# A change to a kernel

A Trainium2 kernel in raw Bass. Each change is traced through the code before it is run; then its result is given, and at the end why.

## The kernel

This version passes the check below. Parts that the changes do not touch are left out, as marked.

~~~python
import concourse.bass as bass
from concourse import mybir
from contextlib import ExitStack
P = 128
D = 48
TJ = 4
CHUNK = P * TJ
CH = 4
GROUP = CH * CHUNK
RING = 2 * CH
NODE_BLOCKS = 7
SEARCH_BLOCK = 256
SEARCH_STEP = 9
SEARCH_RING = 11
SEARCH_OWN = 8
# ... lines 16 to 35 stand in the diff
        self.turn = turn + k // RING
        self.n = turn * RING + k
        self.pair = self.slot // 2
        self.at_pair_start = self.slot % 2 == 0
        self.fixed = isinstance(self.n, int)
def by_chunks(stages, count):
    in_steps([(lag, lambda n, stage=stage: stage(Chunk(0, n))) for lag, stage in stages], count)
def in_steps(stages, count):
    for step in range(count + max(lag for lag, _ in stages)):
        for lag, stage in stages:
            if lag <= step < count + lag:
                stage(step - lag)
def build(nc, x_in, src_in, dst_in, dst_prev_in, ea0_in, ea3_in, bound_in, w_in,
# ... lines 49 to 56 left out
    B = N // P
    E = dst_in.shape[0]
    EC = E // P
# ... lines 60 to 62 left out
    GROUPS = E // GROUP
    TURNS = GROUPS // 2
    NCH = src_in.shape[1]
    STREAM = NCH * CHUNK // QUADS
    DUOS = -(-NCH // 2)
    HALVES = GROUPS
    NQ = B // NODE_BLOCKS
    HID = L0_W1.shape[1]
    PICKS = stream_picks(NCH)
# ... lines 72 to 75 left out
    SPAN = PICK_SPAN
    PICK_GROUPS = -(-B // SPAN)
# ... lines 78 to 89 left out
    widths = [D, D + 1, D, D]
# ... lines 91 to 101 left out
    with ctx:
# ... lines 103 to 106 left out
        def over(first, stop, name, shape, dt):
            need = mybir.dt.size(dt)
            for n in shape[1:]:
                need *= n
            assert place_of[first] + need <= place_of[stop]
            return nc.alloc_sbuf_tensor_at(name, shape, dt, offset=place_of[first], align_bytes=32)
# ... lines 113 to 124 left out
        ident = sb("ident", [P, P])
# ... lines 126 to 128 left out
        w2_0 = sb("w2_0", [P, D])
        w2_3 = sb("w2_3", [P, HID])
        w3_3 = sb("w3_3", [P, D])
# ... lines 132 to 137 left out
        b1_0 = sb("b1_0", [P, 1])
        b1_3 = sb("b1_3", [P, 1])
        b2_3 = sb("b2_3", [P, 1])
# ... lines 141 to 146 left out
        e_dst = sb("e_dst", [P, EC], i32)
        e_prev = sb("e_prev", [P, EC], i32)
        e_w = sb("e_w", [P, EC])
        e_all = sb("e_all", [P, 3 * EC])
# ... lines 151 to 153 left out
        pick_id_i = sb("pick_id_i", [P, SPAN + PICK_GROUPS], i32)
        pick_id = sb("pick_id", [P, SPAN + PICK_GROUPS])
# ... lines 156 to 170 left out
        idx = sb("idx", [P, NCH, TJ], i32)
        idx4 = e_dst[:, :].rearrange("p (n j) -> p n j", j=TJ)
        G = sb("G", [P, RING, TJ, 112])
        G4 = G[:, :, :, :].rearrange("p a b c -> p (a b c)")[:, 0:RING * TJ * WIDE]\
            .rearrange("p (a j w) -> p a j w", j=TJ, w=WIDE)
        K = sb("K", [P, RING, CHUNK])
        H1 = sb("H1", [P, 4, CHUNK])
        block_more = K[:, 0:2, :].bitcast(i32).rearrange("p a (i e) -> p (a i) e", e=SEARCH_BLOCK)
        S = sb("S", [P, 4, CHUNK])
        S_duo = S[:, :, :].rearrange("p (a i) n -> p a (i n)", a=2)
        O = sb("O", [P, RING, TJ * WIDE])
        mask_f = sb("mask_f", [P, RING // 2, 2 * CHUNK])
        mask_h = mask_f[:, :, :].bitcast(bf16)
        ex = sb("ex", [P, EC // TJ, TJ])
        R = sb("R", [P, 2, NODE_BLOCKS, WIDE])
        u = sb("u", [P, 2, NODE_BLOCKS, D])
        u2 = sb("u2", [P, 2, NODE_BLOCKS, D])
# ... lines 188 to 199 stand in the diff
        pick_x, pick_s, pick_t = (pick_work[:, i, :, :] for i in range(3))
        pT_duo = ctx.enter_context(nc.psum_tensor("pT", [P, 2, CHUNK], f32))
        pT = [pT_duo[:, i, :] for i in range(2)]
        pEven = ctx.enter_context(nc.psum_tensor("pEven", [P, 2, CHUNK], f32))
        pOdd = ctx.enter_context(nc.psum_tensor("pOdd", [P, 2, CHUNK], f32))
        pRows = ctx.enter_context(nc.psum_tensor("pRows", [P, 2, CHUNK], f32))
# ... lines 206 to 214 stand in the diff
        before = pH2[0][:, 0:NODE_BLOCKS * WIDE].rearrange("p (b w) -> p b w", w=WIDE)
        span_id = pH2[0][:, NODE_BLOCKS * WIDE:NODE_BLOCKS * WIDE + PICK_GROUPS]
        edge_span_id = {l: [bank[:, SPAN * D:SPAN * D + PICK_GROUPS] for bank in edge_sum[l]] for l in (0, 3)}
        assert SPAN * D + PICK_GROUPS <= CHUNK
# ... lines 219 to 270 left out
        def per_layer(name, layers=(0, 1, 2, 3)):
            return {l: sem(f"{name}{l}") for l in layers}
# ... lines 273 to 275 left out
        MLP = (0, 3)
# ... lines 277 to 283 left out
        weighted = per_layer("weighted", (1,))
        transposed = per_layer("transposed", MLP)
        src_copied = per_layer("src_copied", MLP)
# ... lines 287 to 290 left out
        picks_marked = per_layer("picks_marked", STREAMED)
        picks_summed = per_layer("picks_summed", STREAMED)
        picks_placed = per_layer("picks_placed", (1,))
        turned_out = per_layer("turned_out", STREAMED)
        stream_mask_in = [sem(f"stream_mask_in{i}") for i in range(2)]
        dst_spread = per_layer("dst_spread", MLP)
        hidden1 = per_layer("hidden1_", MLP)
        relu1 = per_layer("relu1_", MLP)
# ... lines 299 to 304 stand in the diff
        half_stored = [sem(f"half_stored{i}") for i in range(2)]
        KROWS = {0: 128, 3: 112}
        FIRST_DUO = {1: 0, 2: 2}
        SPLIT_BEFORE = {0: 0, 1: 1, 2: 1 + NQ, 3: 2 + NQ}
        EDGE_PICKS_BEFORE = {0: 0, 3: len(EDGE_PICKS[0])}
        def edge_pick_at(l, n):
            return EDGE_PICKS[l].index(n) if n in EDGE_PICKS[l] else None
        def edge_row_count(l, i):
            return 16 * (i // 2 + 1 + (sum(k % 2 == i % 2 for k in range(len(EDGE_PICKS[0]))) if l == 3 else 0))
        def gathers_of(l, n):
            if l in MLP and n in EDGE_PICKS[l]:
                return [j for j in range(TJ) if j != PICK_COLUMN]
            picked = l in STREAMED and n in PICKS and n // 2 >= FIRST_DUO[l]
            return [j for j in range(TJ) if not (picked and j == PICK_COLUMN)]
# ... lines 319 to 324 stand in the diff
        def column(v):
            return v.rearrange("(h o) -> h o", o=1)
        def on_all(v):
            return v.rearrange("(o d) -> o d", o=1).to_broadcast([P, D])
        weight_loads = [
# ... lines 330 to 333 left out
            (w2_0[:, :], L0_W2), (w2_3[:, :], L3_W2), (w3_3[:, :], L3_W3),
            (wq[0:D, 0, 1, :], thetaT_in), (wq[D + 1:2 * D + 1, 1, 1, :], thetaT_in),
            (phi2[0:D, 0, :], phiT_in), (phi2[D + 1:2 * D + 1, 1, :], phiT_in),
            (b1_0[:, :], column(L0_b1)), (b1_3[:, :], column(L3_b1)), (b2_3[:, :], column(L3_b2)),
# ... lines 338 to 341 left out
        first_view = first_rows[0:E, :].rearrange("(n p j) d -> n p j d", p=P, j=TJ)
        block = ctx.enter_context(nc.Block())
        @block.sync
        def _(sp):
# ... lines 346 to 352 left out
            sp.dma_start(e_dst[:, :], dst_in.rearrange("(p c) -> p c", p=P)).then_inc(edges_in, 16)
            sp.dma_start(e_prev[:, :], dst_prev_in.rearrange("(p c) -> p c", p=P)).then_inc(edges_in, 16)
            sp.dma_start(pick_i[:, 0, :], pick_rows_in.rearrange("(p i) -> p i", p=P)).then_inc(pick_in, 16)
            sp.dma_start(pick_i[:, 1, :], pick_cols_in).then_inc(pick_in, 16)
            def store_h(v, q):
                sp.wait_ge(h_made[v], q + 1)
                bs = slice(q * NODE_BLOCKS, (q + 1) * NODE_BLOCKS)
                sp.dma_start(table[v].rearrange("(p b) d -> p b d", p=P)[:, bs, :],
                             h[:, bs, 0:widths[v]]).then_inc(h_stored[v], 16)
# ... lines 362 to 366 left out
            for l in range(4):
# ... lines 368 to 372 left out
                def load_masks(half, l=l):
                    if half >= HALVES:
                        return
                    if half >= 2:
                        sp.wait_ge(scanned[l], CH // 2 * (half - 1))
                    cols = CH * QUAD * TJ
                    mrow, rows = (decay_row, mask_f) if l == 1 else (restart_row, mask_h)
                    by_stream = mrow[0:QUADS * STREAM].rearrange("(a e) -> a e", a=QUADS)
                    first, stop = half * cols, min((half + 1) * cols, STREAM)
# ... lines 382 to 395 left out
                def store_half(half, l=l, rows_view=rows_view):
                    sp.wait_ge(turned_out[l], half + 1)
                    first, chunks = half % 2 * CH, range(half * CH, min((half + 1) * CH, NCH))
                    sp.dma_start(rows_view[chunks.start:chunks.stop, :, :].rearrange("c p w -> p c w"),
                                 O[:, first:first + len(chunks), 0:TJ * WIDE]).then_inc(half_stored[half % 2], 16)
                def load(c, l=l):
# ... lines 402 to 405 left out
                    pair = slice(c.slot, c.slot + 2)
                    edges = bass.ds(c.n * CHUNK, 2 * CHUNK)
                    if l in MLP:
                        if not first_turn:
                            sp.wait_ge(transposed[l], done)
                        for i in range(2):
                            sp.dma_start(G[:, c.slot + i, :, 64:112],
                                         first_view[bass.ds(c.n + i, 1), :, :, :].rearrange("o p j d -> (o p) j d"))\
                              .then_inc(first_in[c.pair], 16)
                        if not first_turn:
                            sp.wait_ge(hidden1[l], done)
                        ks = K[:, pair, :].rearrange("k c n -> k (c n)")
                        if l == 0:
                            sp.dma_start(ks[48:64, :], ea0_in[0:16, edges]).then_inc(ea_in[c.pair], 16)
                            sp.dma_start(ks[112:128, :], ea0_in[16:32, edges]).then_inc(ea_in[c.pair], 16)
                        else:
                            sp.dma_start(ks[48:64, :], ea3_in[:, edges]).then_inc(ea_in[c.pair], 16)
                    if not first_turn:
                        sp.wait_ge(scanned[l], done)
                    sp.dma_start(mask_h[:, c.pair, 0:2 * CHUNK],
# ... lines 426 to 432 stand in the diff
                            sp.wait_ge(edges_marked, EDGE_PICKS_BEFORE[l] + k - 1)
                        row = (FIRST_PICK[l] + k) * P
                        sp.dma_start(mask_f[:, 2 * (k % 2), CHUNK:CHUNK + P],
                                     pick_row[row:row + P].rearrange("(o n) -> o n", o=1).to_broadcast([P, P]))\
                          .then_inc(edge_row_in[k % 2], 16)
# ... lines 438 to 444 stand in the diff
                if l == 2:
                    sp.wait_ge(picks_marked[1], DUOS)
# ... lines 447 to 457 left out
                else:
                    by_chunks([(RING, store), (0, load), (0, load_edge_rows)], NCH)
                if l in STREAMED:
                    for half in range(2):
                        sp.wait_ge(half_stored[half], 16 * TURNS * l)
                    for a in range(QUADS - 1):
                        end_row = (NCH - 1) * CHUNK + (a + 1) * QUAD * TJ - 1
                        sp.dma_start(tail[:, a, :], prefix[l][end_row:end_row + 1, :].to_broadcast([P, WIDE]))\
                          .then_inc(tails_in, 16)
# ... lines 467 to 472 stand in the diff
                    for a in range(QUADS):
                        sp.dma_start(e_w[a * QUAD:(a + 1) * QUAD, :].rearrange("r (g p) -> r g p", p=QUAD),
                                     ex_row[a * STREAM:a * STREAM + E // QUADS].rearrange("(g r p) -> r g p", r=QUAD, p=QUAD))\
                          .then_inc(ex_in, 16)
                if l == 1:
                    for q in range(NQ):
                        sp.wait_ge(hq_copied, 4 * q + 4)
                        bs = slice(q * NODE_BLOCKS, (q + 1) * NODE_BLOCKS)
# ... lines 481 to 485 left out
            for q in range(NQ):
                sp.wait_ge(out_made, q + 1)
                bs = slice(q * NODE_BLOCKS, (q + 1) * NODE_BLOCKS)
                sp.dma_start(out.rearrange("(p b) d -> p b d", p=P)[:, bs, :], x[:, bs, :]).then_inc(out_stored, 16)
            sp.wait_ge(out_stored, 16 * NQ)
            for stored in rows_stored + half_stored:
                sp.wait_ge(stored, 16 * TURNS * 2)
# ... lines 493 to 498 left out
        def _(pool):
            pool.iota(node_id_i[:, :], pattern=[[1, B + 1]], base=-1, channel_multiplier=B).then_inc(node_id_set, 1)
            pool.iota(pick_id_i[:, 0:SPAN], pattern=[[1, SPAN]], base=0, channel_multiplier=0).then_inc(node_id_set, 1)
            pool.iota(pick_id_i[:, SPAN:SPAN + PICK_GROUPS], pattern=[[1, PICK_GROUPS]], base=0,
                      channel_multiplier=PICK_GROUPS).then_inc(node_id_set, 1)
            pool.memset(ident[:, :], 0.0).then_inc(ident_set, 1)
# ... lines 505 to 525 left out
            for l in range(4):
# ... lines 527 to 533 left out
                for n in range(NCH):
                    slot = n % RING
# ... lines 536 to 543 left out
                    if l in STREAMED and n >= RING and n % 2 == 0:
                        pool.wait_ge(scanned[l], (n - RING) // 2 + 1)
                    rows, at = (G, idx) if l in MLP else (G4, idx4)
                    for j in gathers_of(l, n):
                        pool.indirect_dma_start(rows[:, slot, j, 0:widths[l]], None, table[l],
                                                bass.IndirectOffsetOnAxis(ap=at[:, n, j:j + 1], axis=0))\
                            .then_inc(gathered[slot], 16)
# ... lines 551 to 553 left out
                if l in MLP:
                    for stored in rows_stored:
                        pool.wait_ge(stored, 16 * TURNS * layers_stored)
                else:
                    for stored in half_stored:
                        pool.wait_ge(stored, 16 * TURNS * layers_stored)
# ... lines 560 to 574 left out
        def _(act):
# ... lines 576 to 608 left out
            act.dma_start(e_w[:, :], w_in.rearrange("(p c) -> p c", p=P)).then_inc(w_edge_in, 16)
            act.wait_ge(wq_zeroed, 2)
            for part, data in weight_loads:
                act.dma_start(part, data).then_inc(weights_in, 16)
# ... lines 613 to 628 left out
            act.activation(e_max[:, :], e_w[:, :], ACT.Exp).then_inc(ex_made, 1)
# ... lines 630 to 634 left out
            def copy_hT(q):
# ... lines 636 to 638 left out
                act.activation(K[0:2 * (D + 1), q % 2, 0:CHUNK - P], pT[q % 2][0:2 * (D + 1), 0:CHUNK - P], ACT.Copy)
                act.activation(K[0:D + 1, q % 2, CHUNK - P:CHUNK], pT[q % 2][0:D + 1, CHUNK - P:CHUNK], ACT.Copy)\
                   .then_inc(hT_copied, 1)
            def copy_products(q):
                bs = slice(q * NODE_BLOCKS, (q + 1) * NODE_BLOCKS)
                for i, (first, stop) in enumerate(PAIRED):
                    act.wait_ge(hq_made, 2 * q + i + 1)
                    made = pQ[i][q % 2][:, 0:(stop - first) * 2 * D].rearrange("p (b k d) -> p b k d", k=2, d=D)
                    act.activation(hq[:, bs, :][:, first:stop, :], made[:, :, 0, :], ACT.Copy).then_inc(hq_copied, 1)
                    act.activation(h[:, q * NODE_BLOCKS + first:q * NODE_BLOCKS + stop, 0:D], made[:, :, 1, :], ACT.Copy)\
                       .then_inc(hq_copied, 1)
            for l in range(4):
                def copy_src(c, l=l):
                    act.wait_ge(transposed[l], c.n + 1)
                    if not (c.fixed and c.n < RING):
                        act.wait_ge(hidden1[l], c.n - (RING - 1))
# ... lines 655 to 663 stand in the diff
                    act.activation(H1[:, c.slot % 4, :], bank[:, :], ACT.Relu, bias=b1_3[:, :])\
# ... lines 665 to 672 stand in the diff
                    if d == 0:
                        act.wait_ge(ex_turned, 1)
                    act.wait_ge(picks_placed[l], d + 1)
                    for n in chunks_of(d):
                        for j in range(TJ):
                            picked = j not in gathers_of(l, n)
                            g = G4[:, n % RING, j, 0:D + (0 if picked else 1)]
                            last = act.activation(g, g, ACT.Copy, scale=ex[:, n, j:j + 1])
                            if picked:
# ... lines 682 to 694 stand in the diff
                    in_steps([(0, weight_rows)], DUOS)
                v = l + 1
# ... lines 697 to 711 left out
        def _(pe):
# ... lines 713 to 715 left out
            def multiply_h():
                pe.wait_ge(wq_made, 1)
                pe.wait_ge(scanned[1], DUOS)
                for q in range(NQ):
# ... lines 720 to 733 left out
                    for i, (first, stop) in enumerate(PAIRED):
                        for k in range(first, stop, 2):
                            n = min(2, stop - k)
                            last = pe.matmul(pQ[i][q % 2][:, (k - first) * 2 * D:(k - first + n) * 2 * D],
# ... lines 738 to 740 left out
                        last.then_inc(hq_made, 1)
# ... lines 742 to 745 left out
            def add_group(out, rows_of, g):
                first, stop = g * SPAN, min((g + 1) * SPAN, B)
                for part in (h_high, h_low):
                    last = pe.matmul(out[:, 0:(stop - first) * D], rows_of[:, g, :],
                                     part[:, first:stop, :].rearrange("p b d -> p (b d)"),
                                     start=False, stop=g == PICK_GROUPS - 1 and part is h_low)
                return last
# ... lines 753 to 755 left out
            def add_rows(d, g):
                for k in range(len(picks_of(d))):
                    last = add_group(pick_sum[d % 2][:, k, :], onehot[:, d % 2 * 2 + k, :, :], g)
                return last
            def sum_picks(l):
                first = FIRST_DUO[l]
                if l == 1:
                    pe.wait_ge(picks_marked[l], 2)
                    for g in range(PICK_GROUPS):
                        pe.wait_ge(split_made, SPLIT_BEFORE[l] + -(-min((g + 1) * SPAN, B) // NODE_BLOCKS))
                        for d in range(2):
                            if g == 0:
                                hide_unchosen_of(d)
                            last = add_rows(d, g)
                    last.then_inc(picks_summed[l], 2)
                    first = 2
                else:
                    pe.wait_ge(split_made, SPLIT_BEFORE[l] + 1)
                for d in range(first, DUOS):
                    pe.wait_ge(picks_marked[l], d + 1 - FIRST_DUO[l])
                    hide_unchosen_of(d)
                    for g in range(PICK_GROUPS):
                        last = add_rows(d, g)
                    last.then_inc(picks_summed[l], 1)
            for l in range(4):
# ... lines 781 to 786 left out
                def transpose_rows(c, l=l, rows_T=rows_T):
                    pe.wait_ge(gathered[c.slot], gathered_by(l, c))
                    if c.at_pair_start:
                        pe.wait_ge(first_in[c.pair], ((0 if l == 0 else TURNS) + c.turn + 1) * 32)
                    if not (c.fixed and c.n < 2):
                        pe.wait_ge(dst_spread[l], c.n - 1)
                        pe.wait_ge(src_copied[l], c.n - 1)
                    o = pT[c.slot % 2][:, :].rearrange("k (p j) -> k p j", j=TJ)
                    for j in range(TJ):
                        last = pe.transpose(o[0:rows_T, :, j], G[:, c.slot, j, 0:rows_T], ident[:, :])
                    last.then_inc(transposed[l], 1)
                def layer_1(c, l=l):
                    pe.wait_ge(src_copied[l], c.n + 1)
# ... lines 800 to 832 stand in the diff
                        if k == 0:
                            pe.wait_ge(edges_marked, EDGE_PICKS_BEFORE[l] + i + 1)
# ... lines 835 to 845 stand in the diff
            own = [0]
            def link(ins):
                own[0] += 1
                ins.then_inc(vector_done, 1)
                dve.wait_ge(vector_done, own[0])
# ... lines 851 to 860 left out
            link(dve.memset(K[:, RING - 1, CHUNK - 1:CHUNK], 0.0))
            link(dve.memset(S[:, 3, CHUNK - 1:CHUNK], 0.0))
            def over_features(v):
                return v.rearrange("p (b o) -> p b o", o=1).to_broadcast([P, NODE_BLOCKS, D])
            def layernorm(v, q):
                bs = slice(q * NODE_BLOCKS, (q + 1) * NODE_BLOCKS)
# ... lines 867 to 872 left out
            def finish_norm(v, q):
# ... lines 874 to 877 left out
                dve.scalar_tensor_tensor(h[:, bs, 0:D], u[:, s, :, :], 0.0, over_features(ns[:, s, 3, :]),
                                         ALU.max, ALU.mult).then_inc(h_made[v], 1)
# ... lines 880 to 903 left out
            for g in range(STEPS):
# ... lines 905 to 913 left out
                if g == STEPS - 1:
                    dve.wait_ge(edges_in, 32)
                    link(dve.tensor_tensor(e_start[:, :], e_dst[:, :], e_prev[:, :], ALU.not_equal))
                    dve.tensor_scalar(e_half[:, :], e_start[:, :], -1.0, 1.0, ALU.mult, ALU.add).then_inc(same_made, 1)
                    dve.tensor_scalar(e_half2[:, :], e_start[:, :], -BIG, None, ALU.mult).then_inc(same_made, 1)
# ... lines 919 to 950 left out
            dve.tensor_scalar(minus_big[:, :], ident[:, :], -BIG, None, ALU.mult).then_inc(ident_done, 1)
# ... lines 952 to 967 left out
            dve.scalar_tensor_tensor(pick_s[:, 0, :], pick_s[:, 0, :], float(PICK_GROUPS), pick_t[:, 0, :],
                                     ALU.mult, ALU.add).then_inc(pick_made, 1)
# ... lines 970 to 989 left out
            dve.tensor_tensor(e_tmp[:, :], e_w[:, :], e_max[:, :], ALU.subtract).then_inc(ex_arg_made, 1)
# ... lines 991 to 993 left out
            dve.tensor_scalar(e_w[:, :], e_w[:, :], 0.0, None, ALU.min).then_inc(ex_arg_made, 1)
            dve.wait_ge(ex_made, 2)
            link(dve.tensor_scalar(e_start[:, :], e_start[:, :], -1.0, 1.0, ALU.mult, ALU.add))
            dve.tensor_tensor(e_max[:, :], e_max[:, :], e_start[:, :], ALU.mult).then_inc(decay_made, 1)
# ... lines 998 to 1000 left out
            for l in range(4):
                def mask_of(c, rows):
                    k = c.slot % 2
                    return mask_h[rows, c.pair, k * CHUNK:(k + 1) * CHUNK]
                def spread_dst(c, l=l):
                    if c.at_pair_start:
                        dve.wait_ge(mask_in[c.pair], ((0 if l == 0 else TURNS) + c.turn + 1) * 16)
                    dve.wait_ge(transposed[l], c.n + 1)
                    if not (c.fixed and c.n == 0):
                        dve.wait_ge(dst_spread[l], c.n)
                    if not (c.fixed and c.n < RING):
                        dve.wait_ge(hidden1[l], c.n - (RING - 1))
                    r = slice(64, 64 + D)
                    dve.tensor_tensor_scan(K[r, c.slot, :], mask_of(c, r), pT[c.slot % 2][r, :],
                                           K[r, (c.slot - 1) % RING, CHUNK - 1:CHUNK], ALU.mult, ALU.add)\
                       .then_inc(dst_spread[l], 1)
                def place_edge_pick(c, l=l):
                    i = edge_pick_at(l, c.n + RING)
                    if i is None:
                        return
                    dve.wait_ge(edges_summed, EDGE_PICKS_BEFORE[l] + i + 1)
                    out = edge_sum[l][i % len(edge_sum[l])]
# ... lines 1023 to 1048 stand in the diff
                def by_row(v):
                    return v.rearrange("q (j b f) -> q b j f", j=TJ, f=QUAD)
                def mark_picks(d, l=l):
                    if d >= DUOS:
                        return
                    turn = (DUOS // PICK_RING if l == 2 else 0) + d // PICK_RING
                    if l == 2 and d % PICK_RING < FIRST_DUO[2]:
                        turn -= 1
                    dve.wait_ge(pick_row_in[d % PICK_RING], (turn + 1) * 16)
                    k = len(picks_of(d))
                    row = mask_f[:, d % PICK_RING, CHUNK:CHUNK + k * P].rearrange("p (k o n) -> p k o n", k=k, o=1)
                    dve.tensor_tensor(onehot[:, d % 2 * 2:d % 2 * 2 + k, :, :],
                                      row.to_broadcast([P, k, PICK_GROUPS, P]),
                                      span_id.rearrange("p (k g o) -> p k g o", k=1, o=1)
                                      .to_broadcast([P, k, PICK_GROUPS, P]), ALU.is_equal).then_inc(picks_marked[l], 1)
                def place_picks(d, l=l):
# ... lines 1065 to 1068 left out
                    k, slot = len(picks), PICKS[picks[0]] % RING
                    last = dve.tensor_reduce(G4[:, slot:slot + k, PICK_COLUMN, 0:D],
                                             pick_sum[d % 2][:, 0:k, 0:SPAN * D]
                                             .rearrange("p k (b d) -> p k d b", d=D), AX, ALU.max)
                    if l == 1:
                        last.then_inc(picks_placed[l], 1)
# ... lines 1075 to 1078 left out
                def turn_in(d, l=l):
# ... lines 1080 to 1084 left out
                    for i in range(len(chunks_of(d))):
                        last = dve.transpose(by_half(pT[d % 2][:, :], i),
# ... lines 1087 to 1089 left out
                def scan_streams(d, l=l):
                    half = d // 2
                    if d % 2 == 0:
                        dve.wait_ge(stream_mask_in[half % 2], ((l - 1) * TURNS + half // 2 + 1) * 16)
                    cols = 2 * QUAD * TJ
                    mask = (mask_f if l == 1 else mask_h)[:, 2 * (half % 2), d % 2 * cols:(d % 2 + 1) * cols]
                    op0, op1 = (ALU.add, ALU.max) if l == 2 else (ALU.mult, ALU.add)
                    for fb in range(2):
                        at = slice(fb * cols, (fb + 1) * cols)
                        last = dve.tensor_tensor_scan(S_duo[:, d % 2, at], mask, pT[d % 2][:, at],
                                                      S_duo[:, (d - 1) % 2, at.stop - 1:at.stop], op0, op1)
                    last.then_inc(scanned[l], 1)
                def turn_out(d, l=l):
                    dve.wait_ge(scanned[l], d + 1)
                    if d % 2 == 0 and d >= 4:
                        dve.wait_ge(half_stored[d // 2 % 2], ((l - 1) * TURNS + d // 4) * 16)
                    for i in range(len(chunks_of(d))):
                        last = dve.transpose(by_row(O[:, (2 * d + i) % RING, 0:W4]), by_half(S_duo[:, d % 2, 0:CHUNK], i))
                    if d % 2 == 1:
                        last.then_inc(turned_out[l], 1)
# ... lines 1110 to 1112 left out
                        mark_picks(d + 2)
                if l == 3:
                    dve.wait_ge(picks_summed[2], DUOS - FIRST_DUO[2])
# ... lines 1116 to 1121 stand in the diff
                    dve.wait_ge(h_made[0], NQ)
                    split_rows(slice(0, B))
                if l == 2:
# ... lines 1125 to 1130 left out
                    dve.wait_ge(hq_stored, 16 * NQ)
                    dve.tensor_tensor(h_low[:, :, :], hq[:, :, :], h_high[:, :, :].bitcast(f32), ALU.subtract)\
                       .then_inc(split_made, 1)
# ... lines 1134 to 1143 stand in the diff
                    in_steps(stages, DUOS)
                if l == 0:
                    dve.wait_ge(transposed[0], NCH)
                    dve.wait_ge(hidden1[0], NCH)
                    dve.wait_ge(pick_stored, 16)
                    link(dve.tensor_copy(span_id, pick_id[:, SPAN:SPAN + PICK_GROUPS]))
# ... lines 1150 to 1153 left out
                    dve.transpose(ex[:, :, :].rearrange("p n j -> p (n j)"), e_w[:, :]).then_inc(ex_turned, 1)
                if l in STREAMED:
                    dve.wait_ge(tails_in, 16 * (QUADS - 1) * l)
                    link(dve.tensor_copy(carried[:, 0, :], tail[:, 0, :]))
                    for a in range(1, QUADS - 1):
                        at = tail[:, a, D + a:D + a + 1]
                        if l == 2:
                            link(dve.tensor_scalar(tail_gap[:, a - 1:a], at, -1.0, BIG, ALU.add, ALU.mult))
                            at = tail_gap[:, a - 1:a]
                        op0, op1 = (ALU.add, ALU.max) if l == 2 else (ALU.mult, ALU.add)
# ... lines 1164 to 1178 left out
                for q in range(NQ + 1):
# ... lines 1180 to 1185 left out
                    rows = R[:, s, :, 0:D]
# ... lines 1187 to 1229 left out
def kernel(**inputs):
# ... lines 1231 to 1246 left out
    chunks = -(-edges // CHUNK)
# ... lines 1248 to 1280 left out
~~~

## The check

Each version is built for the chip and then run in the instruction-level simulator with its race detector on. The run must end, and the outputs must be finite and agree with the reference within bounds. A version can fail by a data race, a semaphore race, a deadlock, NaN or inf, wrong values, a read of memory that it has not written, or a refusal by the build. The simulator fills memory that was never written with NaN and refuses most reads of bytes that still belong to an earlier tile.

## Change 1, to the kernel above

~~~diff
--- before.py
+++ after.py
@@ -16,20 +16,24 @@
 WIDE = 64
 QUAD = 32
 QUADS = P // QUAD
+HIGH = 64
 PICK_SPAN = 10
 PICK_SLOTS = (1, 2, 3, 5, 6, 7)
 PICK_EXTRA = RING + 4
 PICK_COLUMN = TJ - 1
 PICK_RING = 4
-EDGE_PICK_CYCLE = {0: 3, 3: 6}
-EDGE_PICK_LAG = {0: 5, 3: 6}
+EDGE_PICK_CYCLE = {0: (7, (0, 2, 4)), 3: (4, (0,))}
+EDGE_PICK_LAG = 4
+EDGE_PICK_STEPS = 2
 SCATTER_AT = 6
 ROUND = 1.5 * 2.0 ** 23
 BIG = 3.0e38
 def stream_picks(chunks):
     return [n for n in range(chunks) if n % RING in PICK_SLOTS or n % (2 * RING) == PICK_EXTRA]
 def edge_picks(l, chunks):
-    return list(range(RING + EDGE_PICK_LAG[l], chunks, EDGE_PICK_CYCLE[l]))
+    cycle, places = EDGE_PICK_CYCLE[l]
+    first = RING + EDGE_PICK_LAG
+    return [n for n in range(first, chunks) if (n - first) % cycle in places]
 class Chunk:
     def __init__(self, turn, k):
         self.slot = k % RING
@@ -188,12 +192,15 @@
         ns = sb("ns", [P, 2, 6, NODE_BLOCKS])
         place_of["K4"] = place_of["K"] + 4 * 4 * CHUNK
         place_of["S3"] = place_of["S"] + 3 * 4 * CHUNK
+        acc = over("e_w", "e_all", "acc", [P, 3, CHUNK], f32)
+        carried_row = over("pick_id_i", "pick_id", "carried_row", [P, 1], f32)
         h_high = over("e_all", "e_halves", "h_high", [P, B, D], f32r)
         h_low = over("bound_i", "idx", "h_low", [P, B, D], f32r)
         hq = over("bound_i", "idx", "hq", [P, B, D], f32)
         onehot = over("K", "S", "onehot", [P, PICK_RING, PICK_GROUPS, P], f32r)
-        edge_onehot = [over("e_prev", "e_w", "edge_onehot0", [P, PICK_GROUPS, P], f32r),
-                       over("H1", "S", "edge_onehot1", [P, PICK_GROUPS, P], f32r)]
+        edge_onehot_even = over("e_prev", "e_w", "edge_onehot_even", [P, PICK_GROUPS, P], f32r)
+        edge_onehot = {0: [edge_onehot_even, over("H1", "S", "edge_onehot_odd0", [P, PICK_GROUPS, P], f32r)],
+                       3: [edge_onehot_even, over("e_dst", "e_prev", "edge_onehot_odd3", [P, PICK_GROUPS, P], f32r)]}
         unchosen = over("e_halves", "pick_id_i", "unchosen", [P, NP_ALL, SPAN], f8)
         pick_i = over("K4", "H1", "pick_i", [P, 2, NP_ALL], i32)
         pick_work = over("H1", "S3", "pick_work", [P, 3, 2, NP_ALL], f32)
@@ -206,9 +213,12 @@
         pH1 = [pEven[:, 0, :], pOdd[:, 0, :]]
         pH2 = [pEven[:, 1, :], pOdd[:, 1, :]]
         pO = [pRows[:, i, :] for i in range(2)]
-        rows_bank = {0: pO, 3: [pO[0]]}
         pick_sum = [pRows, pOdd]
-        edge_sum = {0: [pH2[1], pH2[0]], 3: [pO[1]]}
+        first_bank = {0: pH1, 3: [pH1[0]]}
+        second_bank = pH2[0]
+        edge_sum = {0: [pH2[1], pH2[0]], 3: [pH2[1], pH1[1]]}
+        turned_rows, timed_rows = pO
+        TURN = HIGH + D
         pQ = [pO, [pH1[1], pH2[1]]]
         PAIRED = ((0, 4), (4, NODE_BLOCKS))
         carried = pH1[0][:, 0:(QUADS - 1) * WIDE].rearrange("p (a w) -> p a w", w=WIDE)
@@ -299,6 +309,7 @@
         hidden2 = per_layer("hidden2_", (3,))
         relu2 = per_layer("relu2_", (3,))
         scanned = per_layer("scanned")
+        rows_timed = per_layer("rows_timed", MLP)
         rows_made = per_layer("rows_made", MLP)
         rows_copied = per_layer("rows_copied", MLP)
         rows_stored = per_pair("rows_stored")
@@ -319,6 +330,8 @@
         def gathered_by(l, c):
             before_l = sum(len(gathers_of(k, n)) for k in range(l) for n in range(c.slot, NCH, RING))
             return 16 * (before_l + sum(len(gathers_of(l, n)) for n in range(c.slot, c.n + 1, RING)))
+        def ends_pair(c):
+            return not c.at_pair_start or c.n + 1 == NCH
         def block_of(c):
             slot = c % SEARCH_RING
             return block_dst[:, slot, :] if slot < SEARCH_OWN else block_more[:, slot - SEARCH_OWN, :]
@@ -426,7 +439,7 @@
                                  same_row[edges].rearrange("(o n) -> o n", o=1).to_broadcast([P, 2 * CHUNK]))\
                       .then_inc(mask_in[c.pair], 16)
                 def load_edge_rows(c, l=l):
-                    i = edge_pick_at(l, c.n + RING + EDGE_PICK_LAG[l] - 2)
+                    i = edge_pick_at(l, c.n + RING + EDGE_PICK_LAG - 2)
                     first = range(2) if c.n == 0 else []
                     for k in [*first, *([i] if i is not None and i >= 2 else [])]:
                         if k >= 2:
@@ -438,7 +451,7 @@
                 def store(c, l=l, rows_view=rows_view):
                     if c.at_pair_start and c.n + 1 < NCH:
                         return
-                    sp.wait_ge(rows_copied[l], c.n + 1)
+                    sp.wait_ge(rows_copied[l], c.n // 2 + 1)
                     W, first = TJ * D, c.slot // 2 * 2
                     sp.dma_start(rows_view[c.n // 2 * 2:c.n + 1, :, :].rearrange("c p w -> p c w"),
                                  O[:, first:c.slot + 1, 0:W]).then_inc(rows_stored[c.pair], 16)
@@ -467,6 +480,7 @@
                 if l == 0:
                     sp.wait_ge(pick_stored, 16)
                     sp.wait_ge(scanned[0], NCH)
+                    sp.wait_ge(rows_made[0], -(-NCH // 2))
                     for d in range(PICK_RING):
                         load_pick_rows(d, 1)
                     sp.wait_ge(ex_stored, 32)
@@ -655,9 +669,11 @@
                     act.activation(K[0:D, c.slot, :], pT[c.slot % 2][0:D, :], ACT.Copy).then_inc(src_copied[l], 1)
                 def relu_1(c, l=l):
                     act.wait_ge(hidden1[l], c.n + 1)
-                    bank = pH1[c.slot % 2]
+                    bank = first_bank[l][c.n % len(first_bank[l])]
                     if l == 0:
-                        act.activation(bank[:, :], bank[:, :], ACT.Relu, bias=b1_0[:, :]).then_inc(relu1[l], 1)
+                        if c.n >= 4:
+                            act.wait_ge(rows_timed[l], c.n - 3)
+                        act.activation(S[:, c.slot % 4, :], bank[:, :], ACT.Relu, bias=b1_0[:, :]).then_inc(relu1[l], 1)
                         return
                     if not (c.fixed and c.n < 4):
                         act.wait_ge(hidden2[l], c.n - 3)
@@ -665,8 +681,10 @@
                        .then_inc(relu1[l], 1)
                 def relu_2(c, l=l):
                     act.wait_ge(hidden2[l], c.n + 1)
-                    bank = pH2[c.slot % 2]
-                    act.activation(bank[:, :], bank[:, :], ACT.Relu, bias=b2_3[:, :]).then_inc(relu2[l], 1)
+                    if c.n >= 4:
+                        act.wait_ge(rows_timed[l], c.n - 3)
+                    act.activation(S[:, c.slot % 4, :], second_bank[:, :], ACT.Relu, bias=b2_3[:, :])\
+                       .then_inc(relu2[l], 1)
                 def weight_rows(d, l=l):
                     for n in chunks_of(d):
                         act.wait_ge(gathered[n % RING], gathered_by(l, Chunk(0, n)))
@@ -682,13 +700,20 @@
                                 last = act.activation(G4[:, n % RING, j, D:D + 1], ex[:, n, j:j + 1], ACT.Copy)
                     last.then_inc(weighted[l], 1)
                 def copy_rows(c, l=l):
-                    act.wait_ge(rows_made[l], c.n + 1)
-                    if c.at_pair_start and not (c.fixed and c.n < RING):
-                        act.wait_ge(rows_stored[c.pair], ((0 if l == 0 else TURNS) + c.turn) * 16)
-                    W = TJ * widths[l]
-                    act.activation(O[:, c.slot, 0:W], rows_bank[l][c.n % len(rows_bank[l])][:, 0:W], ACT.Copy).then_inc(rows_copied[l], 1)
-                stages = {0: [(0, copy_src), (1, relu_1), (3, copy_rows)],
-                          3: [(0, copy_src), (1, relu_1), (3, copy_rows), (1, relu_2)]}
+                    if not ends_pair(c):
+                        return
+                    first, turn = c.n // 2 * 2, c.turn
+                    act.wait_ge(rows_made[l], c.n // 2 + 1)
+                    if first >= RING:
+                        act.wait_ge(rows_stored[c.pair], ((0 if l == 0 else TURNS) + turn) * 16)
+                    for n in range(first, c.n + 1):
+                        at = n % 2 * HIGH
+                        last = act.activation(O[:, n % RING, 0:TJ * D].rearrange("p (j d) -> p j d", d=D),
+                                              turned_rows[:, 0:TJ * TURN].rearrange("p (j w) -> p j w", w=TURN)
+                                              [:, :, at:at + D], ACT.Copy)
+                    last.then_inc(rows_copied[l], 1)
+                stages = {0: [(0, copy_src), (1, relu_1), (4, copy_rows)],
+                          3: [(0, copy_src), (1, relu_1), (4, copy_rows), (1, relu_2)]}
                 if l in MLP:
                     by_chunks(stages[l], NCH)
                 elif l == 1:
@@ -800,33 +825,40 @@
                     pe.wait_ge(dst_spread[l], c.n + 1)
                     if c.at_pair_start:
                         pe.wait_ge(ea_in[c.pair], (c.turn + 1) * 32 if l == 0 else TURNS * 32 + (c.turn + 1) * 16)
-                    if not (c.fixed and c.n < 2):
-                        pe.wait_ge(relu1[l] if l == 3 else scanned[l], c.n - 1)
+                    if c.n >= len(first_bank[l]):
+                        pe.wait_ge(relu1[l], c.n - len(first_bank[l]) + 1)
                     k = KROWS[l]
                     w = w1_0 if l == 0 else w1_3
-                    pe.matmul(pH1[c.slot % 2][:, :], w[0:k, :], K[0:k, c.slot, :], start=True, stop=True)\
+                    pe.matmul(first_bank[l][c.n % len(first_bank[l])][:, :], w[0:k, :], K[0:k, c.slot, :], start=True, stop=True)\
                       .then_inc(hidden1[l], 1)
                 def layer_2(c, l=l):
                     pe.wait_ge(relu1[l], c.n + 1)
-                    if not (c.fixed and c.n < 2):
+                    if c.n >= 1:
+                        pe.wait_ge(relu2[l], c.n)
+                    pe.matmul(second_bank[:, :], w2_3[:, :], H1[:, c.slot % 4, :], start=True, stop=True)\
+                      .then_inc(hidden2[l], 1)
+                def time_rows(c, l=l):
+                    pe.wait_ge((relu1 if l == 0 else relu2)[l], c.n + 1)
+                    if c.n >= 2:
                         pe.wait_ge(scanned[l], c.n - 1)
-                    pe.matmul(pH2[c.slot % 2][:, :], w2_3[:, :], H1[:, c.slot % 4, :], start=True, stop=True)\
-                      .then_inc(hidden2[l], 1)
-                def make_rows(c, l=l):
+                    at = c.n % 2 * HIGH
+                    pe.matmul(timed_rows[at:at + D, :], (w2_0 if l == 0 else w3_3)[:, :], S[:, c.slot % 4, :],
+                              start=True, stop=True).then_inc(rows_timed[l], 1)
+                def turn_rows(c, l=l):
+                    if not ends_pair(c):
+                        return
+                    pair = c.n // 2
                     pe.wait_ge(scanned[l], c.n + 1)
-                    banks = len(rows_bank[l])
-                    if c.n >= banks:
-                        pe.wait_ge(rows_copied[l], c.n - banks + 1)
-                    w = widths[l]
-                    s = S[:, c.slot % 4, :].rearrange("k (p j) -> k p j", j=TJ)
+                    if pair >= 1:
+                        pe.wait_ge(rows_copied[l], pair)
+                    rows = acc[0:TURN, pair % 3, :].rearrange("k (p j) -> k p j", j=TJ)
                     for j in range(TJ):
-                        o = rows_bank[l][c.n % len(rows_bank[l])][:, j * w:(j + 1) * w]
-                        last = pe.matmul(o, s[:, :, j], (w2_0 if l == 0 else w3_3)[:, :], start=True, stop=True)
+                        last = pe.transpose(turned_rows[:, j * TURN:(j + 1) * TURN], rows[:, :, j], ident[0:TURN, 0:TURN])
                     last.then_inc(rows_made[l], 1)
                 def sum_edge_pick(c, l=l):
-                    steps = min(EDGE_PICK_CYCLE[l], EDGE_PICK_LAG[l] - 2)
+                    steps = EDGE_PICK_STEPS
                     for k in range(steps):
-                        i = edge_pick_at(l, c.n + RING + EDGE_PICK_LAG[l] - 2 - k)
+                        i = edge_pick_at(l, c.n + RING + EDGE_PICK_LAG - 2 - k)
                         if i is None:
                             continue
                         out = edge_sum[l][i % len(edge_sum[l])]
@@ -835,11 +867,12 @@
                             pe.wait_ge(split_made, SPLIT_BEFORE[l] + (1 if l == 0 else NQ))
                             hide_unchosen(out, FIRST_PICK[l] + i)
                         for g in range(PICK_GROUPS * k // steps, PICK_GROUPS * (k + 1) // steps):
-                            last = add_group(out, edge_onehot[i % len(edge_sum[l])], g)
+                            last = add_group(out, edge_onehot[l][i % len(edge_sum[l])], g)
                         if k == steps - 1:
                             last.then_inc(edges_summed, 1)
-                stages = {0: [(0, transpose_rows), (1, layer_1), (3, make_rows), (0, sum_edge_pick)],
-                          3: [(0, transpose_rows), (1, layer_1), (3, make_rows), (1, layer_2), (0, sum_edge_pick)]}[l]
+                stages = {0: [(0, transpose_rows), (1, layer_1), (2, time_rows), (4, turn_rows), (0, sum_edge_pick)],
+                          3: [(0, transpose_rows), (1, layer_1), (2, time_rows), (4, turn_rows), (1, layer_2),
+                              (0, sum_edge_pick)]}[l]
                 by_chunks(stages, NCH)
         @block.vector
         def _(dve):
@@ -1023,26 +1056,30 @@
                     dve.tensor_reduce(G[:, c.slot, PICK_COLUMN, 0:D],
                                       out[:, 0:SPAN * D].rearrange("p (b d) -> p d b", d=D), AX, ALU.max)
                 def mark_edge_pick(c, l=l):
-                    i = edge_pick_at(l, c.n + RING + EDGE_PICK_LAG[l])
+                    i = edge_pick_at(l, c.n + RING + EDGE_PICK_LAG)
                     if i is None:
                         return
                     dve.wait_ge(edge_row_in[i % 2], edge_row_count(l, i))
                     row = mask_f[:, 2 * (i % 2), CHUNK:CHUNK + P]
-                    dve.tensor_tensor(edge_onehot[i % len(edge_sum[l])][:, :, :],
+                    dve.tensor_tensor(edge_onehot[l][i % len(edge_sum[l])][:, :, :],
                                       row.rearrange("p (o n) -> p o n", o=1).to_broadcast([P, PICK_GROUPS, P]),
                                       edge_span_id[l][i % len(edge_sum[l])].rearrange("p (g o) -> p g o", o=1)
                                       .to_broadcast([P, PICK_GROUPS, P]),
                                       ALU.is_equal).then_inc(edges_marked, 1)
                 def scan(c, l=l):
-                    dve.wait_ge((relu1 if l == 0 else relu2)[l], c.n + 1)
-                    if not (c.fixed and c.n == 0):
+                    dve.wait_ge(rows_timed[l], c.n + 1)
+                    if c.at_pair_start and c.n >= 6:
+                        dve.wait_ge(rows_made[l], c.n // 2 - 2)
+                    at, pair = c.n % 2 * HIGH, c.n // 2
+                    r = slice(at, at + D)
+                    carry_in = 0.0
+                    if c.n >= 1:
                         dve.wait_ge(scanned[l], c.n)
-                    if not (c.fixed and c.n < 4):
-                        dve.wait_ge(rows_made[l], c.n - 3)
-                    data = (pH1 if l == 0 else pH2)[c.slot % 2][:, :]
-                    dve.tensor_tensor_scan(S[:, c.slot % 4, :], mask_of(c, slice(0, P)), data,
-                                           S[:, (c.slot - 1) % 4, CHUNK - 1:CHUNK], ALU.mult, ALU.add)\
-                       .then_inc(scanned[l], 1)
+                        of = HIGH - at
+                        link(dve.tensor_copy(carried_row[r, :],
+                                             acc[of:of + D, (c.n - 1) // 2 % 3, CHUNK - 1:CHUNK]))
+                        carry_in = carried_row[r, :]
+                    dve.tensor_tensor_scan(acc[r, pair % 3, :], mask_of(c, r), timed_rows[r, :], carry_in, ALU.mult, ALU.add).then_inc(scanned[l], 1)
                 W4 = TJ * WIDE
                 def by_half(v, i):
                     return v.rearrange("q (f n j e) -> q f n j e", n=2, j=TJ, e=QUAD)[:, :, i, :, :]
@@ -1116,6 +1153,8 @@
                     link(dve.memset(K[64:64 + D, RING - 1, CHUNK - 1:CHUNK], 0.0))
                     for ids in edge_span_id[3]:
                         link(dve.tensor_copy(ids, pick_id[:, SPAN:SPAN + PICK_GROUPS]))
+                if l in MLP:
+                    link(dve.memset(acc[32:HIGH, :, :].rearrange("p a n -> p (a n)"), 0.0))
                 if l == 0:
                     dve.wait_ge(ex_stored, 32)
                     dve.wait_ge(pick_stored, 16)
@@ -1134,10 +1173,10 @@
                 if l in STREAMED:
                     link(dve.memset(S_duo[:, 1, 2 * P - 1:2 * P], 0.0 if l == 1 else -BIG))
                     link(dve.tensor_copy(S_duo[:, 1, 4 * P - 1:4 * P], seed[:, l - 1:l]))
-                stages = {0: [(0, spread_dst), (0, place_edge_pick), (0, mark_edge_pick), (2, scan)],
+                stages = {0: [(0, spread_dst), (0, place_edge_pick), (0, mark_edge_pick), (3, scan)],
                           1: [(2, turn_out), (0, turn_in), (0, place_next), (1, scan_streams), (0, mark_next)],
                           2: [(2, turn_out), (0, turn_in), (0, place_next), (1, scan_streams), (0, mark_next)],
-                          3: [(0, spread_dst), (0, place_edge_pick), (0, mark_edge_pick), (2, scan)]}[l]
+                          3: [(0, spread_dst), (0, place_edge_pick), (0, mark_edge_pick), (3, scan)]}[l]
                 if l in MLP:
                     by_chunks(stages, NCH)
                 else:
~~~

### Trace

1. Hunks in order.
 - Constants: `HIGH = 64`, new pick cycles `(7, (0, 2, 4))` and `(4, (0,))`, one lag of 4, `EDGE_PICK_STEPS = 2`.
 - SBUF: `acc` [P,3,512] f32 over `e_w`; `carried_row` over `pick_id_i`; layer 3's odd one-hot moves from `H1` to `e_dst`.
 - PSUM: layer 3 has one first bank pH1[0], second bank pH2[0], edge sums pH2[1] and pH1[1]; pO becomes `turned_rows` and `timed_rows`.
 - Semaphores: `rows_timed` is new; `rows_made` and `rows_copied` now count pairs.
 - SP: pair count in `store`, a wait on `rows_made[0]` before `e_w` is reloaded.
 - ACT: relus write S, `copy_rows` works per pair at lag 4.
 - PE: `time_rows` at lag 2, `turn_rows` at lag 4.
 - DVE: scan at lag 3 over 48 rows, carry copy, memset of `acc[32:64]`.

2. Algebra. Before, S held the scanned hidden values and a matmul made rows. Now `time_rows` forms w2.T @ S, [48,512], and the scan follows. The mask is one factor per edge on every partition and the recurrence is linear, so both orders agree. The transpose takes [112,128] for each j with a 112x112 identity and writes [128,112]; four blocks fill 448 of 512 columns. `at:at + D` picks 0:48 or 64:112, and O receives (j d) as before.

3. Are all 112 rows of `acc` written before PE reads them? Scans write 0:48 and 64:112. The memset writes 32:64 in all three slots, linked, before the first scan. For an odd NCH the last pair's high half holds pair-3's data, which is finite and never copied, since the loop stops at c.n.

4. `acc` reuse. Pair 3 (n=6) takes slot 0 and waits for `rows_made` >= 1, pair 0. For n=8, slot 1, the wait is 2. The carry at n=6 reads `acc[64:112, 2, 511]`, pair 2, not yet overwritten; at n=7 it reads slot 0 low, just scanned and waited by `scanned[l], c.n`. The copy is linked before the scan reads `carried_row`. Start partitions are 0 and 64 with 48 rows; mask, PSUM data and scalar all start at the same one.

5. `e_w` lifetime. ACT reads `e_w` for an Exp and DVE waits `ex_made, 2` before layer 0, so the memset follows the printed reader. The line storing the exponentials is left out; `e_tmp` holds the other argument, and an output into `e_w` would collide with the later `min` on it. After layer 0 SP waits for `scanned[0]` NCH and all `rows_made[0]` pairs before the reload. In layer 3 the last use, `dve.transpose(ex, e_w)`, is long over.

6. Space: `acc` needs 6144 bytes, so EC >= 1536. E is not printed. The other overlay sizes suit about 200k edges (EC 1568, 6272 bytes). More picks also enlarge `pick_work`, 24 bytes per pick against 14336, at most 597. With NCH 391: stream 317, layer 0 has 163, layer 3 has 95, in all 575. This fits at that size, but the size is an inference.

7. Does ACT now write S while `pick_work` still lives there? `relu_1(0)` needs `hidden1`, which needs `dst_spread` from DVE. DVE waits `pick_stored, 16` before its layer 0 stages, so both the DVE work and the store have finished.

8. Banks. `time_rows(n)` waits `scanned` >= n-1, so chunk n-2 has left the same half. Its neighbour n-1 may be scanned at the same time in the other half: quadrants 0-1 against 2-3 of one bank. The Trainium skill's PSUM page measures different quadrants of a bank as free of collisions, and `first_mm` clears only the quadrants written. `turn_rows` waits `rows_copied` >= pair, so ACT has left that bank. `layer_1` waits for relu1 of chunk n-2 (layer 0) or n-1 (layer 3). `layer_2` waits `relu2` >= n. S slot n%4 is rewritten after `rows_timed` >= n-3. H1 is held by `hidden2` >= n-3.

9. Edge picks. Pick m is marked at DVE step m-12, summed at PE steps m-10 and m-9, placed at DVE step m-8. Buffers alternate, so m_i - m_(i-2) must be at least 4, with place ahead of mark in a step. Layer 0 gives 12, 14, 16, 19, 21, 23, 26: differences 4, 5, 5, 4. Layer 3 gives 8. At equality, place(i-2) waits `edges_summed` and then mark(i) overwrites. PE's next hide waits `edges_marked`, behind the reduce on the in-order DVE queue. Mark also reads the span ids in the same bank, and PE has then left it.

10. Edge row loads come at SP step m-10 while marking is at DVE step m-12. A hang? At step m-10 `load` needs about `scanned` >= m-16, reached at DVE step m-14. `store(m-18)` needs PE and ACT step m-14. Both precede m-12, so SP can run ahead. For m=16, `load` at SP step 6 has no reuse waits.

11. Other waits at step s, layer 3. `layer_1(s-1)` needs relu1 of s-2, at ACT step s-1, whose `copy_src(s-1)` needs transpose s-1, already issued. `turn_rows(s-4)` needs scan(s-4) at DVE step s-1; that step needs the edge sum of PE step s-2. `layer_2(s-1)` needs relu1 of s-1, served by this step's `transpose_rows` and `layer_1`, both earlier in PE order. It also needs relu2 of s-2, behind `copy_rows(s-5)` in ACT order and `turn_rows(s-5)` on PE at step s-1. `copy_rows` of pair 8-9 waits for the store of pair 0-1 at SP step 9, which needs ACT step 5. No cycle.

12. `e_dst` as one-hot in layer 3: layer 3 gathers with `idx`, and layer 2's gathers through `idx4` have finished before DVE ends layer 2. pH1[1] and pH2[1] get their span ids after `picks_summed[2]`, and no other layer 3 code touches them. `before` in pH2[0] is not used after layer 3.

13. Weighing: no fault was found. The riskiest new access is the carry and slot reuse in `acc`, closed by `dve.wait_ge(rows_made[l], c.n // 2 - 2)` and the wait on `scanned`. What remains is the unprinted size for `acc` and the new pick total. The forecast is a pass.

Verdict before the run: it passes the check (chance of passing: 80 in 100).

### Result

The version passed the check. It also gave the right result on a Trainium2 chip.

## Why change 1 passed

A near version read memory that it had not written, or went out of bounds:

~~~text
RuntimeError: Attempt to read data for sbuf tensor edge_onehot1_56 (id: 79) accessed memory that's potentially conflicting with
  - H1 (line 110, 
~~~

From that version to this one:

~~~diff
--- before.py
+++ after.py
@@ -199,6 +199,7 @@
         hq = over("bound_i", "idx", "hq", [P, B, D], f32)
         onehot = over("K", "S", "onehot", [P, PICK_RING, PICK_GROUPS, P], f32r)
-        edge_onehot = [over("e_prev", "e_w", "edge_onehot0", [P, PICK_GROUPS, P], f32r),
-                       over("H1", "S", "edge_onehot1", [P, PICK_GROUPS, P], f32r)]
+        edge_onehot_even = over("e_prev", "e_w", "edge_onehot_even", [P, PICK_GROUPS, P], f32r)
+        edge_onehot = {0: [edge_onehot_even, over("H1", "S", "edge_onehot_odd0", [P, PICK_GROUPS, P], f32r)],
+                       3: [edge_onehot_even, over("e_dst", "e_prev", "edge_onehot_odd3", [P, PICK_GROUPS, P], f32r)]}
         unchosen = over("e_halves", "pick_id_i", "unchosen", [P, NP_ALL, SPAN], f8)
         pick_i = over("K4", "H1", "pick_i", [P, 2, NP_ALL], i32)
@@ -867,5 +868,5 @@
                             hide_unchosen(out, FIRST_PICK[l] + i)
                         for g in range(PICK_GROUPS * k // steps, PICK_GROUPS * (k + 1) // steps):
-                            last = add_group(out, edge_onehot[i % len(edge_sum[l])], g)
+                            last = add_group(out, edge_onehot[l][i % len(edge_sum[l])], g)
                         if k == steps - 1:
                             last.then_inc(edges_summed, 1)
@@ -1061,5 +1062,5 @@
                     dve.wait_ge(edge_row_in[i % 2], edge_row_count(l, i))
                     row = mask_f[:, 2 * (i % 2), CHUNK:CHUNK + P]
-                    dve.tensor_tensor(edge_onehot[i % len(edge_sum[l])][:, :, :],
+                    dve.tensor_tensor(edge_onehot[l][i % len(edge_sum[l])][:, :, :],
                                       row.rearrange("p (o n) -> p o n", o=1).to_broadcast([P, PICK_GROUPS, P]),
                                       edge_span_id[l][i % len(edge_sum[l])].rearrange("p (g o) -> p g o", o=1)
~~~

The place most easily broken is the second one-hot buffer of layer 3. The old kernel had `edge_sum = {..., 3: [pO[1]]}`, so `i % len(edge_sum[l])` was always 0 in layer 3, and only the buffer over `e_prev` was used. The change gives layer 3 two sums, `[pH2[1], pH1[1]]`, so odd picks take index 1.

In the near version index 1 is `over("H1", "S", "edge_onehot1", ...)` in both layers. Layer 3's `relu_1` writes `H1[:, c.slot % 4, :]` and `layer_2` reads it while the sums run, so a one-hot there shares live bytes. The message says a read of `edge_onehot1_56` conflicts with `H1`. The exact instruction pair is not shown; likely it is the matmul in `add_group` against those writes.

The passing version indexes `edge_onehot[l]` and puts layer 3's odd buffer at `over("e_dst", "e_prev", "edge_onehot_odd3", ...)`. Layer 3 gathers through `idx`, not through `idx4`, the view of `e_dst`. Layer 0 may keep the `H1` overlay, since its `relu_1` now writes S and it has no `layer_2`. The deciding rule comes from the message and the check: the simulator refuses most reads of bytes that still belong to another tensor. The pass on the chip was run for this version only.

The trace in hindsight. The forecast was right. One line of step 1 is too wide: "relus write S" holds for `relu_1` of layer 0 and for `relu_2`, but `relu_1` of layer 3 still writes `H1`, the very tensor of the message. Step 12 decided the case by showing that `e_dst` is free in layer 3, but it never said why `H1` could not serve there, though step 8 followed `H1` through `hidden2`. Step 9's spacing for two alternating buffers recounts correctly: 4, 5, 5, 4 in layer 0 and 8 in layer 3. Step 6 assumed an edge count; the build settles that the checked case fits, not that its size is the assumed one. Step 5 rested on a left-out line for the stored exponentials, and step 10 on left-out lines of `load`. The result shows no fault from either. No step asked who last reads `pick_id_i` under `carried_row`; that went untested in the trace.

To carry over. When a layer gains a second bank and a buffer list is indexed by `i % len(...)`, check which overlay the newly reachable index selects and whether that layer still writes the tensor beneath it.
